# A change to a kernel

A Trainium2 kernel in raw Bass. Each change is traced through the code before it is run; then its result is given, and at the end why.

## The reference

~~~python
import numpy as np
import jax
import jax.numpy as jnp
def _softmax(x, axis=-1):
    return jax.nn.softmax(x, axis=axis)
def _gelu(x):
    return jax.nn.gelu(x, approximate=True)
def _silu(x):
    return jax.nn.silu(x)
def _sigmoid(x):
    return jax.nn.sigmoid(x)
def _layernorm(x, axis=-1, eps=1e-05):
    m = jnp.mean(x, axis=axis, keepdims=True)
    v = jnp.var(x, axis=axis, keepdims=True)
    return (x - m) / jnp.sqrt(v + eps)
def _scatter_add(tgt, idx, src, axis=0):
    return tgt.at[idx].add(src)
def _segment_sum(src, seg, n):
    return jax.ops.segment_sum(src, seg, n)
kernel_name = 'mk_gnn_preln_d2_gnn_r8_333e82'
def setup_inputs(seed: int=0):
    np.random.seed(seed)
    _w = jnp.asarray
    def _rec_inputs():
        import jax
        import jax.numpy as jnp
        _gk = jax.random.key(seed)
        x = -0.000202 + 1 * jax.random.normal(jax.random.fold_in(_gk, 1), (12500, 64), jnp.float32)
        _s = jax.random.randint(jax.random.fold_in(_gk, 2), (200000,), 0, 12500, jnp.int32)
        _d = jax.random.randint(jax.random.fold_in(_gk, 3), (200000,), 0, 12500, jnp.int32)
        _loop = jnp.arange(12500, dtype=jnp.int32)
        src = jnp.concatenate([_s, _d, _loop])
        dst = jnp.concatenate([_d, _s, _loop])
        _o = jnp.argsort(dst, stable=True)
        src = src[_o]
        dst = dst[_o]
        edge_attr_64 = -8.47137e-05 + 0.99988 * jax.random.normal(jax.random.fold_in(_gk, 12), (412500, 64), jnp.float32)
        return (x, src, dst, edge_attr_64)
    x, src, dst, edge_attr_64 = _rec_inputs()
    def _L0_gnn_setup():
        import jax, jax.numpy as jnp
        import numpy as np
        D = 64
        N_ATOMS = 12500
        N_BONDS = 187500
        def _gated_mlp(x, W1, b1, W2, b2, G1, g1, G2, g2):
            h = jax.nn.silu(x @ W1 + b1)
            h = jax.nn.silu(h @ W2 + b2)
            g = jax.nn.silu(x @ G1 + g1)
            g = jax.nn.sigmoid(g @ G2 + g2)
            return h * g
        key = jax.random.key(seed)
        ks = jax.random.split(key, 8)
        s = 1.0 / np.sqrt(D)
        return {'atom_features': jax.random.normal(ks[0], (N_ATOMS, D), jnp.float32), 'bond_features': jax.random.normal(ks[1], (N_BONDS, D), jnp.float32), 'W1': jax.random.normal(ks[2], (D, D), jnp.float32) * s, 'b1': jnp.zeros((D,), jnp.float32), 'W2': jax.random.normal(ks[3], (D, D), jnp.float32) * s, 'b2': jnp.zeros((D,), jnp.float32), 'G1': jax.random.normal(ks[4], (D, D), jnp.float32) * s, 'g1': jnp.zeros((D,), jnp.float32), 'G2': jax.random.normal(ks[5], (D, D), jnp.float32) * s, 'g2': jnp.zeros((D,), jnp.float32), 'bond_atom_indices': jax.random.randint(ks[6], (N_BONDS, 2), 0, N_ATOMS, jnp.int32)}
    _L0_gnn_all = _L0_gnn_setup()
    _L0_gnn_in = {k: v for k, v in _L0_gnn_all.items() if k in ('W1', 'b1', 'W2', 'b2', 'G1', 'g1', 'G2', 'g2')}
    del _L0_gnn_all
    def _L1_gnn_setup():
        import jax, jax.numpy as jnp
        import numpy as np
        N_NODES = 12500
        N_EDGES = 200000
        EMBED_DIM = 64
        NUM_HEADS = 4
        HEAD_DIM = EMBED_DIM // NUM_HEADS
        def mish(x):
            return x * jnp.tanh(jax.nn.softplus(x))
        key = jax.random.key(seed)
        ks = jax.random.split(key, 8)
        x = jax.random.normal(ks[0], (N_NODES, EMBED_DIM), dtype=jnp.float32)
        senders = jax.random.randint(ks[1], (N_EDGES,), 0, N_NODES, dtype=jnp.int32)
        receivers = jax.random.randint(ks[2], (N_EDGES,), 0, N_NODES, dtype=jnp.int32)
        sc = 1.0 / np.sqrt(EMBED_DIM)
        Ws = jax.random.normal(ks[3], (EMBED_DIM, NUM_HEADS, HEAD_DIM), dtype=jnp.float32) * sc
        bs = jnp.zeros((NUM_HEADS, HEAD_DIM), dtype=jnp.float32)
        Wr = jax.random.normal(ks[4], (EMBED_DIM, NUM_HEADS, HEAD_DIM), dtype=jnp.float32) * sc
        br = jnp.zeros((NUM_HEADS, HEAD_DIM), dtype=jnp.float32)
        aw = jax.random.normal(ks[5], (HEAD_DIM,), dtype=jnp.float32) * (1.0 / np.sqrt(HEAD_DIM))
        ab = jnp.zeros((1,), dtype=jnp.float32)
        return {'x': x, 'Ws': Ws, 'bs': bs, 'Wr': Wr, 'br': br, 'aw': aw, 'ab': ab, 'senders': senders, 'receivers': receivers}
    _L1_gnn_all = _L1_gnn_setup()
    _L1_gnn_in = {k: v for k, v in _L1_gnn_all.items() if k in ('Ws', 'bs', 'Wr', 'br', 'aw', 'ab')}
    del _L1_gnn_all
    return {'x': x, 'src': src, 'dst': dst, 'edge_attr_64': edge_attr_64, 'L0_gnn_W1': _L0_gnn_in['W1'], 'L0_gnn_b1': _L0_gnn_in['b1'], 'L0_gnn_W2': _L0_gnn_in['W2'], 'L0_gnn_b2': _L0_gnn_in['b2'], 'L0_gnn_G1': _L0_gnn_in['G1'], 'L0_gnn_g1': _L0_gnn_in['g1'], 'L0_gnn_G2': _L0_gnn_in['G2'], 'L0_gnn_g2': _L0_gnn_in['g2'], 'L1_gnn_Ws': _L1_gnn_in['Ws'], 'L1_gnn_bs': _L1_gnn_in['bs'], 'L1_gnn_Wr': _L1_gnn_in['Wr'], 'L1_gnn_br': _L1_gnn_in['br'], 'L1_gnn_aw': _L1_gnn_in['aw'], 'L1_gnn_ab': _L1_gnn_in['ab']}
def reference(x, src, dst, edge_attr_64, L0_gnn_W1, L0_gnn_b1, L0_gnn_W2, L0_gnn_b2, L0_gnn_G1, L0_gnn_g1, L0_gnn_G2, L0_gnn_g2, L1_gnn_Ws, L1_gnn_bs, L1_gnn_Wr, L1_gnn_br, L1_gnn_aw, L1_gnn_ab):
    import jax
    import jax.numpy as jnp
    def _L0_gnn_ref(atom_features, bond_features, W1, b1, W2, b2, G1, g1, G2, g2, bond_atom_indices):
        import jax, jax.numpy as jnp
        import numpy as np
        D = 64
        N_ATOMS = 12500
        N_BONDS = 187500
        def _gated_mlp(x, W1, b1, W2, b2, G1, g1, G2, g2):
            h = jax.nn.silu(x @ W1 + b1)
            h = jax.nn.silu(h @ W2 + b2)
            g = jax.nn.silu(x @ G1 + g1)
            g = jax.nn.sigmoid(g @ G2 + g2)
            return h * g
        messages = _gated_mlp(bond_features, W1, b1, W2, b2, G1, g1, G2, g2)
        recv = bond_atom_indices[:, 1]
        summed = jax.ops.segment_sum(messages, recv, num_segments=atom_features.shape[0])
        return atom_features + summed
    def _L1_gnn_ref(x, Ws, bs, Wr, br, aw, ab, senders, receivers):
        import jax, jax.numpy as jnp
        import numpy as np
        N_NODES = 12500
        N_EDGES = 200000
        EMBED_DIM = 64
        NUM_HEADS = 4
        HEAD_DIM = EMBED_DIM // NUM_HEADS
        def mish(x):
            return x * jnp.tanh(jax.nn.softplus(x))
        n = x.shape[0]
        s_proj = jnp.einsum('nf,fhd->nhd', x, Ws) + bs
        r_proj = jnp.einsum('nf,fhd->nhd', x, Wr) + br
        se = s_proj[senders]
        re = r_proj[receivers]
        logits = jnp.einsum('ehd,d->eh', mish(se + re), aw) + ab[0]
        lmax = jax.ops.segment_max(logits, receivers, num_segments=n)
        ex = jnp.exp(logits - lmax[receivers])
        denom = jax.ops.segment_sum(ex, receivers, num_segments=n)
        alpha = ex / denom[receivers]
        out = jax.ops.segment_sum(alpha[..., None] * se, receivers, num_segments=n)
        return out.reshape(n, -1)
    edge_index_t = jnp.stack([src, dst], axis=1)
    h = jnp.maximum(_layernorm(x, axis=-1), 0.0)
    x = x + _L0_gnn_ref(h, edge_attr_64, L0_gnn_W1, L0_gnn_b1, L0_gnn_W2, L0_gnn_b2, L0_gnn_G1, L0_gnn_g1, L0_gnn_G2, L0_gnn_g2, edge_index_t)
    h = jnp.maximum(_layernorm(x, axis=-1), 0.0)
    x = x + _L1_gnn_ref(h, L1_gnn_Ws, L1_gnn_bs, L1_gnn_Wr, L1_gnn_br, L1_gnn_aw, L1_gnn_ab, src, dst)
    return x
_drawn_inputs = setup_inputs
def setup_inputs(seed=0):
    import zlib
    import numpy as np
    out = dict(_drawn_inputs(seed))
    spreads = {'L0_gnn_b1': (0.0, 0.1),
     'L0_gnn_b2': (0.0, 0.1),
     'L0_gnn_g1': (0.0, 0.33),
     'L0_gnn_g2': (0.0, 0.1),
     'L1_gnn_bs': (0.0, 0.314),
     'L1_gnn_br': (0.0, 2.0)}
    factors = {'L1_gnn_Wr': 8.0, 'L1_gnn_aw': 5.338}
    for name, (base, spread) in spreads.items():
        noise = np.random.default_rng([zlib.crc32(name.encode()), seed]).standard_normal(out[name].shape)
        drawn = base * np.exp(spread * noise) if base else spread * noise
        out[name] = jnp.asarray(drawn.astype(out[name].dtype))
    for name, factor in factors.items():
        out[name] = (out[name] * factor).astype(out[name].dtype)
    return out
~~~

## The kernel

This version passes the check below. Parts that the changes do not touch are left out, as marked.

~~~python
import concourse.bass as bass
from concourse import mybir
from contextlib import ExitStack
# ... lines 4 to 9 stand in the diff
P = 128
N = 12500
F = 64
E = 412500
H = 4
HD = F // H
T = 4
CH = -(-E // (T * P))
RUN = CH * T
LAST = (E - (P - 1) * RUN) // T
E2 = E // 2
HB = 512
BLK = 2 * HB
J = BLK // P
NBLK = -(-E2 // BLK)
PAD_P = 86
PAD = (P * RUN - E) // PAD_P * F
NP, NJ = P, 98
NN = NP * NJ
JB = 7
JQ = (4, 3)
NS = NJ // JB
SR = 4
S1, S2, S3 = 75, 55, 100
Q = 3
NC = 102
ROW = F + 2 * H
HE = HD + 1
TA, B = 24, 3
CA = -(-RUN // TA)
TL = (RUN - (CA - 2) * TA) // 2
EARLY = 8
BEYOND = E2 + NBLK * BLK - P * RUN
GANG = 16
HALF = GANG // 2
PATTERN = [(0, 1), (1, 0), (1, 2)]
NPICK = len(PATTERN)
ROUND = 2
LEAD = 2
SHARE = [5, 5, 6]
SB = (CA // B - 3) // ROUND
PICKS = SB * NPICK + LEAD
COMING = [divmod(LEAD + k, NPICK) for k in range(NPICK)]
SP_ROWS = [(ahead, j, g) for ahead, j in COMING for g in range(SHARE[j])]
ACT_ROWS = [(ahead, j, h) for ahead, j in COMING for h in range(SHARE[j] * 2, P // HALF)]
SP_FIRST = [(0, j, g) for j in range(LEAD) for g in range(SHARE[j])]
ACT_FIRST = [(0, j, h) for j in range(LEAD) for h in range(SHARE[j] * 2, P // HALF)]
BIG = 1e30
EPS = 1e-5
def width(c):
    return TL if isinstance(c, int) and c >= CA - 2 else TA
def start(c):
    return (CA - 2) * TA + TL if isinstance(c, int) and c == CA - 1 else c * TA
# ... lines 63 to 66 left out
class Body:
# ... lines 68 to 75 left out
    def picks(self, b):
        if isinstance(self.s, int) and (self.s < 0 or self.chunk(b) == CA - 1):
# ... lines 78 to 81 left out
    def landed(self, b):
        if isinstance(self.s, int) and self.s < 0:
# ... lines 84 to 86 left out
        if isinstance(self.s, int) and self.chunk(b) >= CA - 2:
# ... lines 88 to 94 left out
def wait(eng, sem, value):
    if isinstance(value, int) and value <= 0:
# ... lines 97 to 105 left out
def edge_mlp(nc, R, A, D):
    with ExitStack() as ctx:
# ... lines 108 to 142 left out
        before = sb("before", [P, NJ])
# ... lines 144 to 200 left out
        keep_d = [D["keep"][s * E2:s * E2 + NBLK * BLK].rearrange("(c k) -> c k", k=BLK) for s in range(2)]
        whole_rows = (NBLK - 1) * BLK
        sums_d = [D["sums"][s * E2:s * E2 + whole_rows, :].rearrange("(c p j) f -> p c (j f)", p=P, j=J) for s in range(2)]
        TAIL = E2 - whole_rows
        def row(ap):
# ... lines 206 to 210 left out
        def _(sp):
            one = dict(allow_slow_non_contiguous=True)
            def load(c, b):
                sp.dma_start(edges[b][:, :].unsqueeze(1), edges_d[:, bass.ds(c, 1), :]).then_inc(loaded[b], 16)
            def load_keep(c, b):
                for s in range(2):
                    sp.dma_start(keepb[b][s * F:(s + 1) * F, :], keep_d[s][bass.ds(c, 1), :].to_broadcast([F, BLK])).then_inc(keep_in[b], 16)
            def store(c, b):
                for k in range(2):
                    sp.wait_ge(rows_ready[k], c + 1)
                for s in range(2):
                    sp.dma_start(sums_d[s][:, bass.ds(c, 1), :], rows[b][:, s, :, :].rearrange("p j f -> p (j f)").unsqueeze(1))\
                        .then_inc(stored[b], 16)
            def store_tail():
# ... lines 225 to 228 left out
                for s in range(2):
                    at = s * E2 + whole_rows
                    for p0, p1 in ((0, full // 16 * 16), (full // 16 * 16, full)):
                        sp.dma_start(D["sums"][at + p0 * J:at + p1 * J, :].rearrange("(p j) f -> p (j f)", j=J),
                                     rows[b][p0:p1, s, :, :].rearrange("p j f -> p (j f)")).then_inc(stored[b], 16)
                    sp.dma_start(D["sums"][at + full * J:at + TAIL, :].rearrange("(p j) f -> p (j f)", j=rest),
# ... lines 235 to 256 left out
            sp.dma_start(D["keep"][0:P * RUN].rearrange("(p k) -> p k", p=P), keep16[:, :]).then_inc(keep_out, 16)
            sp.dma_start(row(D["keep"][P * RUN:]), keep16[P - 1:P, RUN - BEYOND:RUN]).then_inc(keep_out, 16)
# ... lines 259 to 262 left out
            sp.dma_start(D["samples"], sample[:, :]).then_inc(sample_out, 16)
            sp.dma_start(D["firsts"].rearrange("(p a) -> p a", a=1), sample[:, 0:1], **one).then_inc(sample_out, 16)
            step(0, 0, first=True)
            sp.wait_ge(sample_out, 32)
            sp.dma_start(samples[:, :], row(D["firsts"]).to_broadcast([P, S1])).then_inc(samples_in, 16)
            sp.wait_ge(zeros_ready, 1)
            sp.dma_start(D["sums"][E:P * RUN, :].rearrange("(p k) f -> p (k f)", p=PAD_P), zeros[0:PAD_P, :]).then_inc(pads_out, 16)
# ... lines 270 to 281 left out
        def _(pe):
# ... lines 283 to 336 left out
        def _(act):
# ... lines 338 to 381 left out
            act.dma_start(mid[:, :], row(dst[E2 - 1:E2 + 1]).to_broadcast([P, 2])).then_inc(near_in, 16)
            act.dma_start(R["wsr"][:, 0:F], A["L1_gnn_Ws"].rearrange("f h d -> f (h d)")).then_inc(later_in, 16)
            act.dma_start(R["wsr"][:, F:2 * F], A["L1_gnn_Wr"].rearrange("f h d -> f (h d)")).then_inc(later_in, 16)
            act.dma_start(R["bsr"][:, 0:F], row(A["L1_gnn_bs"].rearrange("h d -> (h d)")).to_broadcast([P, F])).then_inc(later_in, 16)
            act.dma_start(R["bsr"][:, F:2 * F], row(A["L1_gnn_br"].rearrange("h d -> (h d)")).to_broadcast([P, F])).then_inc(later_in, 16)
            for h in range(H):
                act.dma_start(R["aw"][:, h * HD:(h + 1) * HD], row(A["L1_gnn_aw"]).to_broadcast([P, HD])).then_inc(later_in, 16)
            act.dma_start(R["ab"][:, :], row(A["L1_gnn_ab"]).to_broadcast([P, 1])).then_inc(later_in, 16)
# ... lines 390 to 404 left out
        def _(dve):
            def product(c, m):
                dve.wait_ge(gated, 4 * (c + 1))
                wait(dve, scanned, c - 1)
                nc.vector.scalar_tensor_tensor(msg[m % 2][:, :], gate[m][:, :], 1.0, value[m][:, :], ALU.add, ALU.mult).then_inc(msg_ready, 1)
            def scan(c, m, round, first=False):
# ... lines 411 to 416 left out
                nc.vector.tensor_tensor_scan(sums[m][:, :], keepb[m][:, :], msg[m % 2][:, :], carry, ALU.mult, ALU.add).then_inc(scanned, 1)
# ... lines 418 to 423 left out
            def count(rows, counts, q, size, n):
                cols = bass.ds(q * Q, Q)
                node = nid[:, cols].unsqueeze(2).to_broadcast([P, Q, size])
                wait(dve, counted, n - 1)
                nc.vector.tensor_tensor(below[:, :, 0:size], rows, node, ALU.is_le).then_inc(below_ready, 1)
# ... lines 429 to 431 left out
            def find_first(q, n):
                dve.wait_ge(samples_in, 16)
                count(samples[:, :].unsqueeze(1).to_broadcast([P, Q, S1]), count1, q, S1, n)
                nc.vector.tensor_scalar(block1[:, :], count1[:, bass.ds(q * Q, Q)], -1.0, 0.0, ALU.add, ALU.max).then_inc(block1_known, 1)
            def find_second(q, n):
# ... lines 437 to 439 left out
                nc.vector.tensor_scalar(less[:, :], count2[:, bass.ds(q * Q, Q)], -1.0, 0.0, ALU.add, ALU.max).then_inc(less_ready, 1)
                dve.wait_ge(less_ready, q + 1)
                nc.vector.scalar_tensor_tensor(block2[:, :], block1[:, :], float(S2), less[:, :], ALU.mult, ALU.add).then_inc(block2_known, 1)
# ... lines 443 to 452 left out
            def body(i, n, first=False, second=False, third=False):
                early = isinstance(i, int) and i == 0
# ... lines 455 to 466 left out
            do(nc.vector.tensor_scalar(g2[:, :], g2[:, :], 0.5, None, ALU.mult))
# ... lines 468 to 483 left out
            do(nc.vector.scalar_tensor_tensor(R["mhot"][:, :], R["mhot"][:, :], 0.5, fx[:, 0:1], ALU.mult, ALU.mult))
            do(nc.vector.tensor_tensor(R["onward"][:, :], dsti[:, RUN - 1:RUN], near[:, 1:2], ALU.is_equal))
            do(nc.vector.tensor_tensor(R["whole"][:, :], dsti[:, 0:1], dsti[:, RUN - 1:RUN], ALU.is_equal))
            do(nc.vector.tensor_tensor(R["whole"][:, :], R["whole"][:, :], R["onward"][:, :], ALU.mult))
# ... lines 488 to 500 left out
            do(nc.vector.scalar_tensor_tensor(count2[:, :], count1[:, :], float(S2), count2[:, :], ALU.mult, ALU.add))
            nc.vector.scalar_tensor_tensor(upto[:, :], count2[:, :], float(S3), count3[:, :], ALU.mult, ALU.add).then_inc(upto_ready, 1)
# ... lines 503 to 508 left out
            do(nc.vector.scalar_tensor_tensor(late[:, :], through, float(-(E + 1)), R["pres"][:, :], ALU.add, ALU.mult))
# ... lines 510 to 512 left out
            do(nc.vector.tensor_tensor(late[:, :], late[:, :], R["pres"][:, :], ALU.mult))
# ... lines 514 to 517 left out
            do(nc.vector.tensor_scalar(fx[:, 1:2], pid[:, :], float(RUN), float(RUN), ALU.mult, ALU.add))
            do(nc.vector.tensor_tensor(fx[:, 1:2], fx[:, 0:1], fx[:, 1:2], ALU.is_lt))
            do(nc.vector.tensor_tensor(fx[:, 1:2], fx[:, 1:2], R["cont"][:, :], ALU.mult))
            do(nc.vector.tensor_tensor(fx[:, 0:1], fx[:, 0:1], fx[:, 2:3], ALU.subtract))
            do(nc.vector.tensor_tensor(fx[:, 0:1], fx[:, 0:1], fx[:, 1:2], ALU.mult))
# ... lines 523 to 535 left out
        def _(pool):
            def fetch(q, rows, table, ids, known, sem):
                pool.wait_ge(known, q + 1)
                pool.sem_inc(turn, 1)
                for k in range(Q):
                    pool.indirect_dma_start(out=rows[:, k, :], out_offset=None, in_=table,
                                            in_offset=bass.IndirectOffsetOnAxis(ap=ids[:, k:k + 1], axis=0)).then_inc(sem, 16)
# ... lines 543 to 550 left out
            fetch(0, nodes2, D["samples"], block1, block1_known, nodes2_in)
            with pool.Fori(1, NQ) as q:
                fetch(q - 1, nodes3, blocks3, block2, block2_known, nodes3_in)
                fetch(q, nodes2, D["samples"], block1, block1_known, nodes2_in)
# ... lines 555 to 563 left out
def update_nodes(nc, R, A, D, gathered0):
    with ExitStack() as ctx:
# ... lines 566 to 610 left out
        sums_d = D["sums"]
        s_tab = D["s_proj"].rearrange("(j p) f -> p j f", p=P)
        @block.sync
        def _(sp):
# ... lines 615 to 620 left out
            for m in range(PICKS):
                column = A["src"][column_of(m)::RUN]
                even = column.shape[0] // GANG
                sp.dma_start(R["picks"][0:even, m, :], column[0:even * GANG].rearrange("(g q) -> g q", q=GANG), allow_slow_non_contiguous=True)\
                    .then_inc(picks_in, 16)
                if column.shape[0] < P:
                    sp.dma_start(R["picks"][even:even + 1, m, 0:GANG - 1], column[even * GANG:P - 1].rearrange("(g q) -> g q", g=1),
# ... lines 628 to 636 left out
        def _(pool):
            for j in range(NJ):
                pool.indirect_dma_start(out=agg[:, j, :], out_offset=None, in_=sums_d[0:P * RUN, :],
                                        in_offset=bass.IndirectOffsetOnAxis(ap=R["last"][:, j:j + 1], axis=0)).then_inc(agg_in[j // JB], 16)
            for k in range(NS):
                pool.wait_ge(sr_ready, k + 1)
                for m in range(JB):
                    j = k * JB + m
                    pool.indirect_dma_start(out=sums_d, out_offset=bass.IndirectOffsetOnAxis(ap=R["start"][:, j:j + 1], axis=0),
# ... lines 646 to 648 left out
            for k in range(EARLY):
                pool.indirect_dma_start(out=R["se0"][:, k, :], out_offset=None, in_=D["s_proj"],
                                        in_offset=bass.IndirectOffsetOnAxis(ap=R["src"][:, k:k + 1], axis=0)).then_inc(gathered0, 16)
# ... lines 652 to 654 left out
        def _(pe):
# ... lines 656 to 668 left out
        def _(act):
# ... lines 670 to 692 left out
        def _(dve):
            do = Order(dve, chain)
            wide = [P, JB, F]
            def center(k):
                base = R["base"][:, k * JB:(k + 1) * JB, :]
                dve.wait_ge(agg_in[k], 16 * JB)
                do(nc.vector.scalar_tensor_tensor(base, agg[:, k * JB:(k + 1) * JB, :], 0.5, base, ALU.mult, ALU.add))
                do(nc.vector.tensor_reduce(mu, base, AX, ALU.add))
                do(nc.vector.tensor_scalar(mu, mu, 1.0 / F, None, ALU.mult))
# ... lines 702 to 705 left out
            def scale(k):
                dve.wait_ge(std_h, k + 1)
                do(nc.vector.reciprocal(st[:, :], std[:, :]))
                do(nc.vector.tensor_tensor(xc, xc, st[:, :].unsqueeze(2).to_broadcast(wide), ALU.mult))
# ... lines 710 to 723 left out
            nc.vector.memset(R["picks"][:, :, :], 0).then_inc(padded, 1)
# ... lines 725 to 729 left out
            do(nc.vector.tensor_scalar(mean, mean, 1.0 / F, None, ALU.mult))
# ... lines 731 to 737 left out
            for cols in pairs:
                do(nc.vector.tensor_tensor(wide_x, x[:, cols, :], spread(half_ps[:, F + cols.start:F + cols.stop]), ALU.subtract))
                do(nc.vector.tensor_tensor(wide_x, wide_x, spread(var[:, cols]), ALU.mult))
                do(nc.vector.scalar_tensor_tensor(x[:, cols, :], wide_x, 0.0, x[:, cols, :], ALU.max, ALU.add))
            column = dve.value_load(R["mcol"][0:1, 0:1], min_val=0, max_val=NJ - 1)
            dve.wait_ge(half_in_ps, 1)
            crossing = R["base"][:, bass.ds(column, 1), :]
            do(nc.vector.scalar_tensor_tensor(crossing, half_ps[:, 0:F].unsqueeze(1), R["mhot"][:, :], crossing, ALU.mult, ALU.add))
# ... lines 746 to 752 left out
def attention(nc, R, A, D, gathered0):
    with ExitStack() as ctx:
# ... lines 755 to 782 left out
        heads = sb("heads", [P, F])
        fetched = [sb(f"fetched{j}", [P, F]) for j in range(NPICK)]
        rows = [sb(f"arows{b}", [P, TA, ROW]) for b in range(B)]
        held_ps, work_ps = ps("held_ps", [P, 4 * 512]), ps("work_ps", [P, 4 * 512])
        ex_bank = held_ps[:, 3 * 512:3 * 512 + H * TA]
        def rneg(w):
            return held_ps[:, 0:F * w].rearrange("p (f t) -> p f t", t=w)
        def act_ps(w):
            return work_ps[:, 0:F * w].rearrange("p (f t) -> p f t", t=w)
        def num(w):
            return work_ps[:, 0:H * HE * w].rearrange("p (h e t) -> p h e t", h=H, e=HE)
        def ex_ps(w):
            return ex_bank[:, 0:H * w].rearrange("p (h t) -> p h t", h=H)
        def weighted(w):
            return wse[:, :, :, :].rearrange("p h e t -> p (h e t)")[:, 0:H * HE * w].rearrange("p (h e t) -> p h e t", h=H, e=HE)
        fetched_in = [sem(f"fetched_in{j}") for j in range(NPICK)]
        placed = sem("placed")
        heads_in = sem("heads_in")
        heads_out = sem("heads_out")
        prepared = sem("prepared")
        idx_ready = sem("idx_ready")
        turn = sem("turn")
        act_turn = sem("act_turn")
        sp_turn = sem("sp_turn")
        gathered = [gathered0] + [sem(f"agathered{b}") for b in range(1, B)]
        rs_in = [sem(f"rs_in{b}") for b in range(B)]
        keepf_ready = sem("keepf_ready")
        kneg_ready = sem("kneg_ready")
        rnew_ready = sem("rnew_ready")
        carried = sem("carried")
        held = sem("held")
        rlast_ready = sem("rlast_ready")
        z_ready = sem("z_ready")
        mish_steps = sem("mish_steps")
        r_ready = sem("r_ready")
        chain = sem("chain")
        exin_ready = sem("exin_ready")
        ex_ready = sem("ex_ready")
        dec_ready = sem("dec_ready")
        decf_ready = sem("decf_ready")
        se_used = sem("se_used")
        summed = sem("summed")
        rows_ready = sem("rows_ready")
        state_out = sem("state_out")
        stored = [sem(f"astored{b}") for b in range(B)]
# ... lines 828 to 833 stand in the diff
            def load(c, b):
                w = width(c)
                sp.dma_start(rs[b][:, 0:w, :].rearrange("p k f -> p (k f)"), rs_d[:, bass.ds(start(c) * F, w * F)]).then_inc(rs_in[b], 16)
            def store(c, b):
# ... lines 838 to 854 stand in the diff
                    c = at.chunk(b)
                    if not last:
                        sp.wait_ge(carried, c + 1)
                        load(c + B, b)
                    if not (first and b < 2):
                        store(c - 2, (b + 1) % B)
                    if first:
                        fetch(0, part(SP_FIRST, b, B))
                    elif not whole:
                        fetch(at.s, part(SP_ROWS, at.u * B + b, ROUND * B))
            sp.wait_ge(heads_in, 16)
            sp.dma_start(D["sums"][0:P * RUN, :].rearrange("(p k) f -> p k f", p=P)[:, 0:1, :], heads[:, :].unsqueeze(1)).then_inc(heads_out, 16)
            load(1, 1)
# ... lines 868 to 873 stand in the diff
                    body(Body(s, u))
            body(LAST_TWO[0])
            body(LAST_TWO[1], last=True)
            store(CA - 2, (CA - 2) % B)
            store(CA - 1, (CA - 1) % B)
            for b in range(B):
                sp.wait_ge(stored[b], 16 * NI)
        @block.gpsimd
        def _(pool):
            def gather(at, b):
                c, first = at.chunk(b), at is FIRST
                if not first:
                    pool.wait_ge(se_used, c - B + 1)
                    pool.wait_ge(idx_ready, c - B + 1)
                    pool.sem_inc(turn, 1)
                node = R["src"][:, b * TA:(b + 1) * TA] if first else idx[b][:, :]
                for k in range(EARLY if first and b == 0 else 0, TA - 1 if at.picks(b) else width(c)):
                    pool.indirect_dma_start(out=se[b][:, k, :], out_offset=None, in_=D["s_proj"],
                                            in_offset=bass.IndirectOffsetOnAxis(ap=node[:, k:k + 1], axis=0)).then_inc(gathered[b], 16)
            pool.indirect_dma_start(out=heads[:, :], out_offset=None, in_=D["sums"][0:P * RUN, :],
                                    in_offset=bass.IndirectOffsetOnAxis(ap=R["head"][:, :], axis=0)).then_inc(heads_in, 16)
            for b in range(B):
                gather(FIRST, b)
            with pool.Fori(0, SB) as s:
                for u in range(ROUND):
                    for b in range(B):
                        gather(Body(s, u), b)
            for at in LAST_TWO:
                for b in range(B):
                    gather(at, b)
            for b in range(B):
                pool.wait_ge(gathered[b], LAST_TWO[1].landed(b))
        @block.scalar
        def _(act):
            def spread_keep(c, b):
                w = width(c)
                keep_c = keep[:, bass.ds(start(c), w)]
                nc.scalar.activation(rneg(w), keep_c.unsqueeze(1).to_broadcast([P, F, w]), ACT.Copy).then_inc(keepf_ready, 1)
                nc.scalar.activation(narrow(knegf[b], w), keep_c.unsqueeze(1).to_broadcast([P, H, w]), ACT.Copy, bias=-BIG, scale=BIG)\
                    .then_inc(kneg_ready, 1)
            def index(c, b):
                w = width(c)
                nc.scalar.activation(idx[b][:, 0:w], R["src"][:, bass.ds(start(c), w)], ACT.Copy).then_inc(idx_ready, 1)
            def tanh(c, b):
                w = width(c)
                act.wait_ge(z_ready, c + 1)
                wait(act, r_ready, c)
                nc.scalar.activation(narrow(t1, w), narrow(z[b], w), ACT.Tanh, scale=0.5).then_inc(mish_steps, 1)
            def mish_head(c, b):
                t = narrow(t1, width(c))
                act.wait_ge(mish_steps, c * 3 + 1)
                nc.scalar.activation(t, t, ACT.Square, bias=1.0, scale=-1.0).then_inc(mish_steps, 1)
                act.wait_ge(mish_steps, c * 3 + 2)
                nc.scalar.activation(t, t, ACT.Ln, bias=1.0, scale=0.25).then_inc(mish_steps, 1)
            def mish_tail(c):
# ... lines 929 to 935 stand in the diff
                    if h == SHARE[j] * 2 and not (isinstance(m, int) and m < NPICK):
# ... lines 937 to 946 stand in the diff
                elif isinstance(at.s, int) and at.s == SB:
                    lots = [[] for b in range(B)]
                else:
                    lots = [part(ACT_ROWS, at.u * B + b, ROUND * B) for b in range(B)]
                ahead_s = 0 if at is FIRST else at.s
                for b in range(B):
                    c, first = at.chunk(b), at is FIRST
                    b1, b2 = (b + 1) % B, (b + 2) % B
                    w = width(c)
                    mish_tail(c)
                    if not last:
                        act.wait_ge(gathered[b], at.landed(b))
                        index(c + B, b)
                    fetch(ahead_s, lots[b][0:2])
                    act.wait_ge(exin_ready, c + 1)
                    if not (last and b + 1 >= B):
                        act.wait_ge(z_ready, c + 2)
                    nc.scalar.activation(ex_bank[:, 0:H * w], exin[:, 0:H * w], ACT.Exp).then_inc(ex_ready, 1)
                    nc.scalar.activation(dec[:, 0:H * w + H], decin[:, 0:H * w + H], ACT.Exp).then_inc(dec_ready, 1)
                    act.wait_ge(dec_ready, c + 1)
                    nc.scalar.activation(num(w), dec[:, 0:H * w].rearrange("p (h t) -> p h t", h=H).unsqueeze(2).to_broadcast([P, H, HE, w]),
                                         ACT.Copy).then_inc(decf_ready, 1)
                    if not first:
                        act.wait_ge(stored[b], at.i * 16)
                    nc.scalar.activation(rows[b][:, 0:w, H * HE:ROW], narrow(mx[b], w).rearrange("p h t -> p t h"), ACT.Copy).then_inc(rows_ready, 1)
                    if not (last and b + 1 >= B):
                        tanh(c + 1, b1)
                    if not (last and b + 2 >= B):
                        act.wait_ge(se_used, c + 1)
                        spread_keep(c + 2, b2)
                    ahead, _ = at.after(b + 2)
                    if not (last and b + 2 >= B) and ahead.picks(b2):
                        j = PATTERN.index((ahead.u, b2))
                        act.wait_ge(fetched_in[j], ahead.s * (16 * P) + 16 * P)
                        nc.scalar.activation(se[b2][:, TA - 1, :], fetched[j][:, :], ACT.Copy).then_inc(placed, 1)
                    if not (last and b + 1 >= B):
                        mish_head(c + 1, b1)
                    fetch(ahead_s, lots[b][2:])
                    act.wait_ge(summed, c + 1)
                    nc.scalar.activation(rows[b][:, 0:w, 0:H * HE], num(w).rearrange("p h e t -> p t (h e)"), ACT.Copy).then_inc(rows_ready, 1)
            act.sem_inc(placed, NPICK)
            act.wait_ge(prepared, 1)
            spread_keep(0, 0)
            act.wait_ge(z_ready, 1)
            spread_keep(1, 1)
# ... lines 992 to 1000 left out
        def _(dve):
            flat = lambda x: x.rearrange("p f t -> p (f t)")
            STEP = 15
            def receivers(at, b, more=True):
# ... lines 1005 to 1010 left out
                nc.vector.scalar_tensor_tensor(new, hold, 1.0, rs[b][:, 0:w, :].rearrange("p k f -> p f k"),
                                               ALU.subtract, ALU.mult).then_inc(rnew_ready, 1)
                dve.wait_ge(rnew_ready, c + 1)
                wait(dve, rlast_ready, c)
                nc.vector.scalar_tensor_tensor(new[:, :, 0], rs[b][:, 0, :], km1[:, bass.ds(c, 1)], rlast[:, :], ALU.mult, ALU.add)\
                    .then_inc(carried, 1)
                dve.wait_ge(carried, c + 1)
                nc.vector.tensor_tensor_scan(held_ps[:, 0:F * w], held_ps[:, 0:F * w], flat(new), 0.0, ALU.mult, ALU.add)\
                    .then_inc(held, 1)
                dve.wait_ge(held, c + 1)
                if more:
                    nc.vector.tensor_scalar(rlast[:, :], hold[:, :, w - 1], keep0[:, bass.ds(c + 1, 1)], None, ALU.mult).then_inc(rlast_ready, 1)
            def add_senders(at, b):
# ... lines 1024 to 1026 left out
                dve.wait_ge(gathered[b], at.landed(b))
                if at.picks(b):
                    dve.wait_ge(placed, at.pick(b) + (NPICK + 1))
                nc.vector.tensor_tensor(narrow(z[b], w), se[b][:, 0:w, :].rearrange("p k f -> p f k"), rneg(w), ALU.subtract).then_inc(z_ready, 1)
            def body(at, last=False):
                for b in range(B):
                    c, before = at.chunk(b), (b + 2) % B
                    w, ago = width(c), width(c - 1)
                    end = narrow(mx[before], ago)[:, :, ago - 1]
                    mish, lgs, lgs_b, kneg, top, sums = act_ps(w), narrow(lg, w), narrow(lgb, w), narrow(knegf[b], w), narrow(mx[b], w), weighted(w)
                    steps, fade, exs = step[:, 0:H * w], decin[:, 0:H * w], ex_ps(w)
                    do = Order(dve, chain, c * STEP + PREP)
                    dve.wait_ge(r_ready, c + 1)
                    do(nc.vector.scalar_tensor_tensor(mish, mish, 0.5, narrow(z[b], w), ALU.subtract, ALU.mult))
                    do(nc.vector.tensor_tensor(mish, mish, R["aw"][:, :].unsqueeze(2).to_broadcast([P, F, w]), ALU.mult))
                    do(nc.vector.tensor_reduce(lgs, mish.rearrange("p (h d) t -> p h t d", h=H), AX, ALU.add))
                    do(nc.vector.tensor_scalar(lgs_b, lgs, R["ab"][:, :], None, ALU.add))
                    do(nc.vector.scalar_tensor_tensor(lgs_b[:, :, 0], end, kn0[:, bass.ds(c, 1)], lgs_b[:, :, 0],
                                                      ALU.add, ALU.max))
                    dve.wait_ge(kneg_ready, c + 1)
                    if at is not FIRST:
                        dve.wait_ge(rows_ready, (c - B) * 2 + 2)
                    do(nc.vector.tensor_tensor_scan(flat(top), flat(kneg), flat(lgs_b), 0.0, ALU.add, ALU.max))
                    do(nc.vector.tensor_tensor(steps[:, 1:], flat(top)[:, 0:H * w - 1], flat(kneg)[:, 1:], ALU.add))
                    do(nc.vector.tensor_tensor(fade, steps, flat(top), ALU.subtract))
                    do(nc.vector.scalar_tensor_tensor(decin[:, H * w:H * w + H], end, kn0[:, bass.ds(c, 1)], top[:, :, 0],
                                                      ALU.add, ALU.subtract))
                    do(nc.vector.scalar_tensor_tensor(exin[:, 0:H * w], flat(lgs), R["ab"][:, :], flat(top), ALU.add, ALU.subtract))
                    dve.sem_inc(exin_ready, 1)
                    if not (last and b + 1 >= B):
                        add_senders(at, b + 1)
                    dve.wait_ge(ex_ready, c + 1)
                    do(nc.vector.tensor_copy(sums[:, :, HD, :], exs))
                    nc.vector.tensor_tensor(sums[:, :, 0:HD, :], se[b][:, 0:w, :].rearrange("p k (h d) -> p h d k", h=H),
                                            exs.unsqueeze(2).to_broadcast([P, H, HD, w]), ALU.mult).then_inc(se_used, 1)
                    dve.wait_ge(dec_ready, c + 1)
                    do(nc.vector.tensor_tensor(tmp[:, :, :], nlast[:, :, :], dec[:, H * w:H * w + H].unsqueeze(2).to_broadcast([P, H, HE]), ALU.mult))
                    dve.wait_ge(se_used, c + 1)
                    do(nc.vector.tensor_tensor(sums[:, :, :, 0], sums[:, :, :, 0], tmp[:, :, :], ALU.add))
                    dve.wait_ge(decf_ready, c + 1)
                    do(nc.vector.tensor_tensor_scan(work_ps[:, 0:H * HE * w], work_ps[:, 0:H * HE * w],
                                                    sums.rearrange("p h e t -> p (h e t)"), 0.0, ALU.mult, ALU.add))
                    do(nc.vector.tensor_copy(nlast[:, :, :], num(w)[:, :, :, w - 1]))
                    dve.sem_inc(summed, 1)
                    assert do.n == STEP, do.n
# ... lines 1072 to 1077 stand in the diff
            do(nc.vector.tensor_copy(keep0[:, CA - 1:CA], keep[:, start(CA - 1):start(CA - 1) + 1]))
            do(nc.vector.tensor_scalar(km1[:, :], keep0[:, :], -1.0, None, ALU.add))
            do(nc.vector.tensor_scalar(kn0[:, :], km1[:, :], BIG, None, ALU.mult))
            do(nc.vector.memset(keep[:, 0:(CA - 1) * TA:TA], 0.0))
            do(nc.vector.memset(keep[:, start(CA - 1):start(CA - 1) + 1], 0.0))
            do(nc.vector.tensor_scalar(R["aw"][:, :], R["aw"][:, :], 2.0, None, ALU.mult))
            do(nc.vector.memset(rlast[:, :], 0.0))
            do(nc.vector.memset(nlast[:, :, :], 0.0))
            do(nc.vector.memset(mx[B - 1][:, :, :], -BIG))
            do(nc.vector.memset(step[:, 0:1], -BIG))
            dve.sem_inc(prepared, 1)
            PREP = do.n
            receivers(FIRST, 0)
            add_senders(FIRST, 0)
            receivers(FIRST, 1)
            body(FIRST)
            with dve.Fori(0, SB) as s:
                for u in range(ROUND):
                    body(Body(s, u))
            body(LAST_TWO[0])
            body(LAST_TWO[1], last=True)
            nc.vector.tensor_copy(R["state"][:, 0:H * HE], nlast[:, :, :].rearrange("p h e -> p (h e)")).then_inc(state_out, 1)
            nc.vector.tensor_copy(R["state"][:, H * HE:ROW], narrow(mx[(CA - 1) % B], TL)[:, :, TL - 1]).then_inc(state_out, 1)
            dve.wait_ge(state_out, 2)
def finish(nc, R, A, D, out, ABW=F + H):
    with ExitStack() as ctx:
        def sb(name, shape, dt=f32):
            return ctx.enter_context(nc.sbuf_tensor(name, shape, dt))
        def ps(name, shape):
            return ctx.enter_context(nc.psum_tensor(name, shape, f32))
        def sem(name):
            return ctx.enter_context(nc.semaphore(name))
        drop = sb("drop", [P, H])
        drop_t = sb("drop_t", [H, P])
        mx_t = sb("mx_t", [H, P + 1])
        mio = sb("mio", [P, 2, H])
        e = sb("e", [P, 2, H])
        add = sb("add", [P, ABW])
        mul = sb("mul", [P, ABW])
        mul_t = sb("mul_t", [ABW, P])
        cin_t = sb("fcin_t", [ABW, P + 1])
        cin = sb("cin", [P, ABW])
        got = sb("fgot", [P, ROW])
        mt = sb("mt", [P, H])
        q = [sb(f"q{b}", [NP, JB, ROW]) for b in range(2)]
# ... lines 1123 to 1140 left out
        def _(sp):
            with sp.Fori(0, NS // 2) as i:
                for b in range(2):
                    sp.wait_ge(res_ready, i * 2 + b + 1)
                    sp.dma_start(out_v[:, bass.ds((i * 2 + b) * JB, JB), :], res[b][:, :, :]).then_inc(out_done[b], 16)
# ... lines 1146 to 1148 left out
        def _(pool):
            at = lambda ap: bass.IndirectOffsetOnAxis(ap=ap, axis=0)
            pool.indirect_dma_start(out=got[:, :], out_offset=None, in_=D["states"], in_offset=at(R["mend"][:, :])).then_inc(got_in, 16)
            pool.wait_ge(mended, 1)
            pool.indirect_dma_start(out=D["states"], out_offset=at(R["mend"][:, :]), in_=got[:, :], in_offset=None).then_inc(mended_out, 16)
            pool.wait_ge(mended_out, 16)
            for k in range(NS):
                wait(pool, taken, k - 1)
                for m in range(JB):
                    pool.indirect_dma_start(out=q[k % 2][:, m, :], out_offset=None, in_=D["states"],
                                            in_offset=at(R["end"][:, k * JB + m:k * JB + m + 1])).then_inc(gathered[k % 2], 16)
        @block.tensor
        def _(pe):
# ... lines 1162 to 1174 left out
        def _(act):
# ... lines 1176 to 1179 left out
        def _(dve):
# ... lines 1181 to 1187 left out
            nc.vector.tensor_scalar(drop[:, :], R["whole"][:, :].to_broadcast([P, H]), -1.0, BIG, ALU.add, ALU.mult).then_inc(pe_do[0], 1)
# ... lines 1189 to 1198 left out
            do(nc.vector.tensor_scalar(e[:, 0, :], e[:, 0, :], R["whole"][:, :], None, ALU.mult))
            do(nc.vector.tensor_scalar(e[:, 1, :], e[:, 1, :], R["onward"][:, :], None, ALU.mult))
            do(nc.vector.tensor_copy(by_head(mul[:, :]), heads_wide(e[:, 0, :])))
            nc.vector.tensor_tensor(by_head(add[:, :]), by_head(R["state"][:, 0:ABW]), heads_wide(e[:, 1, :]), ALU.mult).then_inc(pe_do[2], 1)
            dve.wait_ge(pe_did[2], 1)
            do(nc.vector.tensor_copy(mul_t[:, :], b_ps[0:ABW, 0:P]))
            nc.vector.tensor_tensor_scan(cin_t[:, 1:P + 1], mul_t[:, :], a_ps[0:ABW, 0:P], 0.0, ALU.mult, ALU.add).then_inc(pe_do[3], 1)
# ... lines 1206 to 1212 left out
            do(nc.vector.tensor_scalar(e[:, 1, :], e[:, 1, :], R["cont"][:, :], None, ALU.mult))
            do(nc.vector.tensor_tensor(by_head(got[:, 0:ABW]), by_head(got[:, 0:ABW]), heads_wide(e[:, 0, :]), ALU.mult))
            do(nc.vector.tensor_tensor(by_head(cin[:, :]), by_head(cin[:, :]), heads_wide(e[:, 1, :]), ALU.mult))
            nc.vector.tensor_tensor(got[:, 0:ABW], got[:, 0:ABW], cin[:, :], ALU.add).then_inc(mended, 1)
            for k in range(NS):
# ... lines 1218 to 1221 left out
                do(nc.vector.tensor_tensor(inv[:, :, :], inv[:, :, :], R["pres"][:, cols].unsqueeze(2).to_broadcast([NP, JB, H]), ALU.mult))
                wait(dve, out_done[b], k // 2 * 16)
                nc.vector.tensor_tensor(res[b][:, :, :].rearrange("n j (h d) -> n j h d", h=H),
                                        q_v[:, :, :, 0:HD],
                                        inv[:, :, :].unsqueeze(3).to_broadcast([NP, JB, H, HD]), ALU.mult).then_inc(taken, 1)
                dve.wait_ge(taken, k + 1)
                nc.vector.tensor_tensor(res[b][:, :, :], res[b][:, :, :], R["base"][:, cols, :], ALU.add).then_inc(res_ready, 1)
def gnn_program(nc, A, out):
    D = {
        "keep": nc.dram_tensor("keep", [E2 + NBLK * BLK], bf16).ap(),
        "samples": nc.dram_tensor("samples", [S1, S2], i32).ap(),
        "firsts": nc.dram_tensor("firsts", [S1], i32).ap(),
        "sums": nc.dram_tensor("sums", [P * RUN + NN, F], f32).ap(),
        "states": nc.dram_tensor("states", [P * RUN, ROW], f32).ap(),
        "s_proj": nc.dram_tensor("s_proj", [NN, F], f32).ap(),
    }
    with ExitStack() as ctx:
        shapes = {
# ... lines 1240 to 1244 left out
            "half_state": ([F, P], f32), "picks": ([P // GANG, PICKS, GANG], i32), "se0": ([P, TA, F], f32), "onward": ([P, 1], f32),
            "whole": ([P, 1], f32), "state": ([P, ROW], f32),
        }
        R = {k: ctx.enter_context(nc.sbuf_tensor(f"r_{k}", s, d)) for k, (s, d) in shapes.items()}
        edge_mlp(nc, R, A, D)
        gathered0 = ctx.enter_context(nc.semaphore("agathered0"))
        update_nodes(nc, R, A, D, gathered0)
        attention(nc, R, A, D, gathered0)
        finish(nc, R, A, D, out)
_INS = ["x", "src", "dst", "edge_attr_64", "L0_gnn_W1", "L0_gnn_b1", "L0_gnn_W2", "L0_gnn_b2", "L0_gnn_G1", "L0_gnn_g1",
        "L0_gnn_G2", "L0_gnn_g2", "L1_gnn_Ws", "L1_gnn_bs", "L1_gnn_Wr", "L1_gnn_br", "L1_gnn_aw", "L1_gnn_ab"]
def kernel(**inputs):
# ... lines 1257 to 1261 left out
    for name in _INS:
        a = np.ascontiguousarray(inputs[name])
        if name == "x":
            a = np.ascontiguousarray(np.pad(a, ((0, NN - N), (0, 0))).reshape(NJ, P, F).transpose(1, 0, 2)).reshape(P, NJ * F)
# ... lines 1266 to 1269 left out
    out = nc.dram_tensor("out_0", (NN, F), f32, kind="ExternalOutput").ap()
    gnn_program(nc, args, out)
    rows = run_bass_kernel_spmd(nc, [arrays], core_ids=[0]).results[0]["out_0"]
    return np.ascontiguousarray(rows.reshape(P, NJ, F).transpose(1, 0, 2)).reshape(NN, F)[:N]
~~~

## The check

Each version is built for the chip and then run in the instruction-level simulator with its race detector on. The run must end, and the outputs must be finite and agree with the reference within bounds. A version can fail by a data race, a semaphore race, a deadlock, NaN or inf, wrong values, a read of memory that it has not written, or a refusal by the build. The simulator fills memory that was never written with NaN and refuses most reads of bytes that still belong to an earlier tile.

## Change 1, to the kernel above

~~~diff
--- before.py
+++ after.py
@@ -4,6 +4,7 @@
 f32 = mybir.dt.float32
 bf16 = mybir.dt.bfloat16
 i32 = mybir.dt.int32
+u8 = mybir.dt.uint8
 ALU = mybir.AluOpType
 ACT = mybir.ActivationFunctionType
 AX = mybir.AxisListType.X
@@ -828,6 +829,7 @@
         block = ctx.enter_context(nc.Block(no_gpsimd_drain=True))
         NI = CA // B
         rs_d = D["sums"][0:P * RUN, :].rearrange("(p k) f -> p (k f)", p=P)
+        s_bytes = D["s_proj"].rearrange("n f -> (n f)").bitcast(u8).rearrange("(a n) -> a n", a=1)
         st_d = D["states"][0:P * RUN, :].rearrange("(p k) f -> p (k f)", p=P)
         @block.sync
         def _(sp):
@@ -838,17 +840,19 @@
                 sp.wait_ge(rows_ready, (c + 1) * 2)
                 w = width(c)
                 sp.dma_start(st_d[:, bass.ds(start(c) * ROW, w * ROW)], rows[b][:, 0:w, :].rearrange("p k f -> p (k f)")).then_inc(stored[b], 16)
-            nodes = [sp.alloc_register(f"node{g}") for g in range(GANG)]
+            def registers(name):
+                return [sp.alloc_register(f"{name}_{q}") for q in range(GANG)]
             def fetch(s, pieces):
                 for ahead, j, g in pieces:
                     m = (s + ahead) * NPICK + j
                     if g == 0 and not (isinstance(m, int) and m < NPICK):
                         sp.wait_ge(placed, m + 1)
                         sp.sem_inc(sp_turn, 1)
+                    nodes = registers(f"row{'' if isinstance(s, int) else 's'}{ahead}_{j}_{g}")
                     sp.reg_load(nodes, R["picks"][g:g + 1, bass.ds(m, 1), :].rearrange("a i q -> a (i q)"))
                     for q in range(GANG):
-                        node = sp.snap(nodes[q], min_val=0, max_val=NN - 1)
-                        sp.dma_start(fetched[j][g * GANG + q:g * GANG + q + 1, :], D["s_proj"][bass.ds(node, 1), :]).then_inc(fetched_in[j], 16)
+                        at = sp.snap(nodes[q], donate=True, min_val=0, max_val=(NN - 1) * 4 * F)
+                        sp.dma_start(fetched[j][g * GANG + q:g * GANG + q + 1, :].bitcast(u8), s_bytes[:, bass.ds(at, 4 * F)]).then_inc(fetched_in[j], 16)
             def body(at, last=False):
                 first, whole = at is FIRST, at.s == SB if isinstance(at.s, int) else False
                 for b in range(B):
@@ -868,6 +872,7 @@
             load(2, 2)
             sp.wait_ge(heads_out, 16)
             load(0, 0)
+            sp.wait_ge(prepared, 1)
             body(FIRST)
             with sp.Fori(0, SB) as s:
                 for u in range(ROUND):
@@ -929,7 +934,8 @@
                 act.wait_ge(mish_steps, c * 3 + 3)
                 wait(act, rows_ready, c * 2)
                 nc.scalar.activation(act_ps(width(c)), narrow(t1, width(c)), ACT.Exp, scale=-1.0).then_inc(r_ready, 1)
-            nodes = [act.alloc_register(f"own_node{g}") for g in range(HALF)]
+            def registers(name):
+                return [act.alloc_register(f"{name}_{q}") for q in range(HALF)]
             def fetch(s, pieces):
                 for ahead, j, h in pieces:
                     m = (s + ahead) * NPICK + j
@@ -937,10 +943,11 @@
                         act.wait_ge(placed, m + 1)
                         act.sem_inc(act_turn, 1)
                     g, q0 = h // 2, h % 2 * HALF
+                    nodes = registers(f"own{'' if isinstance(s, int) else 's'}{ahead}_{j}_{h}")
                     act.reg_load(nodes, R["picks"][g:g + 1, bass.ds(m, 1), q0:q0 + HALF].rearrange("a i q -> a (i q)"))
                     for q in range(HALF):
-                        node = act.snap(nodes[q], min_val=0, max_val=NN - 1)
-                        act.dma_start(fetched[j][h * HALF + q:h * HALF + q + 1, :], D["s_proj"][bass.ds(node, 1), :]).then_inc(fetched_in[j], 16)
+                        at = act.snap(nodes[q], donate=True, min_val=0, max_val=(NN - 1) * 4 * F)
+                        act.dma_start(fetched[j][h * HALF + q:h * HALF + q + 1, :].bitcast(u8), s_bytes[:, bass.ds(at, 4 * F)]).then_inc(fetched_in[j], 16)
             def body(at, last=False):
                 if at is FIRST:
                     lots = [part(ACT_FIRST, b, B) for b in range(B)]
@@ -1072,6 +1079,7 @@
                     if not (last and b + 2 >= B):
                         receivers(at, b + 2, more=not (last and b + 2 == B - 1))
             do = Order(dve, chain)
+            do(nc.vector.tensor_scalar(R["picks"][:, :, :], R["picks"][:, :, :], 4 * F, None, ALU.mult))
             do(nc.vector.memset(keep[:, 0:1], 0.0))
             do(nc.vector.tensor_copy(keep[:, 1:RUN], R["keep16"][:, 1:RUN]))
             do(nc.vector.tensor_copy(keep0[:, 0:CA - 1], keep[:, 0:(CA - 1) * TA:TA]))
~~~

### Trace

1. The diff, hunk by hunk.
 - `u8` is a new dtype name at module level.
 - `s_bytes` is a DRAM view of `D["s_proj"]`: `[12544, 64]` f32 flattened, bitcast to bytes and shaped `[1, 3211264]`.
 - SP `fetch`: the 16 shared registers become 16 fresh ones per piece. The snap is donated, with maximum `(NN - 1) * 4 * F`. The source becomes a 256-byte slice, and the destination row of `fetched[j]` is bitcast to u8.
 - SP gains `sp.wait_ge(prepared, 1)` before `body(FIRST)`.
 - ACT `fetch` gets the same rewrite, with 8 registers per piece.
 - DVE gains an in-place multiply of `R["picks"]` by 256 as the first `do`.

2. Constants.
 - CH = ceil(412500/512) = 806, RUN = 3224, CA = ceil(3224/24) = 135, NI = 45.
 - SB = (45 - 3)//2 = 21, and PICKS = 21*3 + 2 = 65.
 - `R["picks"]` is `[8, 65, 16]` i32, 1040 elements on each of 8 partitions.

3. Is the scaled value exact? The Trainium skill's page on VectorE says integer operands are converted to fp32 and are exact only below 2^24. The largest id is 12499, giving 3199744, and the declared bound 12543*256 = 3211008 is also below 16777216. Each product is an integer with a short significand, so the int32 write returns it unchanged. Padding left by `memset(R["picks"][:, :, :], 0)` stays 0.

4. Is the operand legal? The instruction is a `tensor_scalar` on DVE, with SBUF source and destination identical and an immediate scalar. Input and output overlap exactly rather than partially, so the two-port split writes each half only where it was read. The scalar is the Python integer 256 where neighbouring calls pass floats. Since an instruction immediate is fp32, 256 is representable. Nothing printed shows it refused.

5. Who writes `picks` before the multiply?
 - The memset increments `padded`. SP's column loads increment `picks_in`, all inside `update_nodes`; the lines that wait on `picks_in` are left out.
 - In the old code both ACT and SP read the tile in `attention`, which is a later `nc.Block`. DVE now reads it in that same later block.
 - Does anything order DVE there? The DVE preamble already reads `R["keep16"]` and `R["aw"]`, loaded by DMA in an earlier block with no wait here, so the block boundary carries that ordering for DVE. `picks` relies on the same boundary, and the left-out SP wait stands before it. No printed line contradicts this.

6. Can a register load see an unscaled value?
 - SP: `sp.wait_ge(prepared, 1)` stands just before `body(FIRST)`. The earlier SP instructions in the block (head writeback, three loads) do not touch `picks`. The first `reg_load` is inside `fetch(0, part(SP_FIRST, 0, 3))`, after the wait.
 - ACT: `act.wait_ge(prepared, 1)` precedes `spread_keep(0, 0)`. The calls to ACT's body are in lines left out, but they follow the printed preamble, which ends at `spread_keep(1, 1)`. The first fetch is therefore behind the wait too.
 - DVE: `dve.sem_inc(prepared, 1)` follows fourteen `do` calls now. A bare increment is not completion of the preceding engine instruction, so the question is whether the multiply has finished. It is the first link of `chain`, thirteen links before the increment. `Order`'s body is left out, but its use is a counted chain on one semaphore, so later links follow the first link's completion.

7. Does the extra `do` upset counts? `PREP = do.n` is taken after the preamble, so it becomes 14. Bodies start at `c * STEP + PREP`: 14 for c = 0, 29 for c = 1, 14 + 134*15 = 2024 for c = 134. `assert do.n == STEP` concerns the body's own fifteen calls and is untouched. No printed wait compares `chain` with a literal.

8. Could the new SP wait hang? The DVE preamble waits only on its own chain; its first waits on loads come afterwards, in `receivers(FIRST, 0)`. Nothing before `prepared` needs SP's `body(FIRST)`. Loads 0, 1 and 2 are issued before the wait, and `prepared` is never decremented, so two engines can watch it. ACT's `placed` seed of 3 also precedes its own wait. No cycle.

9. Are the byte ranges right? For node n the source is bytes [256n, 256n + 256), which is row n of 64 f32. At the declared maximum it is [3211008, 3211264), ending exactly at the view's end. `fetched[j][r:r+1, :]` is `[1, 64]` f32, hence `[1, 256]` u8. Both sides have 256 contiguous bytes and one dtype, so there is no cast, which HWDGE could not do. The DMA page has the engine count divide the slowest non-unit dim. Each completion still adds 16.

10. Are the fetch counts kept?
 - For j = 0, SP takes g = 0..4 with 16 rows each, rows 0..79. ACT takes h = 10..15 with 8 rows each, rows 80..127. That is 128 rows and 2048 on `fetched_in[0]`, matching `ahead.s * (16 * P) + 16 * P`.
 - For j = 2, SP takes 6*16 = 96 rows and ACT takes h = 12..15, the remaining 32.
 - `g, q0 = h // 2, h % 2 * HALF` is unchanged: h = 11 reads partition 5, columns 8..15, rows 88..95.

11. Do register names repeat?
 - SP in FIRST (integer s): `row0_0_0` to `row0_1_4`, ten pieces. In the loop, s is a runtime value and the prefix is `rows`. COMING is (0,2), (1,0), (1,1), giving 6 + 5 + 5 = 16 pieces split over `u * B + b` = 0..5, each met once.
 - ACT has 6 + 6 pieces in FIRST and 4 + 6 + 6 in the loop, with prefixes `own` and `owns`.
 - The last two bodies have s = 21 = SB, so SP's `whole` and ACT's empty lots skip the fetch. Every name is unique.

12. Are there too many registers? SP creates 26*16 = 416 by name and ACT 28*8 = 224. The old code called `snap` once per row without donation, the same 416 and 224 snapped values, plus 16 and 8 base registers. Each donated register dies at its single `dma_start`, so about 16 are live at once, where formerly the base and the copy could coexist. The Trainium skill does not say how many registers an engine has. No printed line shows the demand rising.

13. Could donation make a value stale? Each piece loads its own registers, then snaps them, then issues. On the next loop trip the same registers are reloaded by the same in-order sequencer after their DMAs were issued. Sharing one set with donation would have been hazardous; `registers(...)` inside the piece loop closes that. The local `at` in `fetch` does not touch the parameter `at` of `body`, since the functions have separate scopes.

14. Does anyone still use `picks` as row ids? `at.picks(b)` is a method. Pool gathers use `R["src"]` and `idx`. Only the two rewritten fetches read the tile, both with byte offsets.

15. Weighing. Arithmetic, bounds, counts and ordering all agree. The riskiest new access is SP's `reg_load` of the freshly scaled tile, closed by `sp.wait_ge(prepared, 1)`. The residual doubt is builder handling of many donated registers, which would show as a refusal. The forecast is a pass.

Verdict before the run: it passes the check (chance of passing: 85 in 100).

### Result

The version passed the check.

## Why change 1 passed

A near version produced NaN or inf:

~~~text
NonfiniteError: fetched0 has 31 nan elements, 0.37841796875%
~~~

From that version to this one (the hunks that bear on the fault; 3 others are left out):

~~~diff
--- before.py
+++ after.py
@@ -829,4 +830,5 @@
         NI = CA // B
         rs_d = D["sums"][0:P * RUN, :].rearrange("(p k) f -> p (k f)", p=P)
+        s_bytes = D["s_proj"].rearrange("n f -> (n f)").bitcast(u8).rearrange("(a n) -> a n", a=1)
         st_d = D["states"][0:P * RUN, :].rearrange("(p k) f -> p (k f)", p=P)
         @block.sync
@@ -846,9 +849,9 @@
                         sp.wait_ge(placed, m + 1)
                         sp.sem_inc(sp_turn, 1)
-                    nodes = [sp.alloc_register(f"node{s if isinstance(s, int) else 'loop'}_{ahead}_{j}_{g}_{q}") for q in range(GANG)]
+                    nodes = registers(f"row{'' if isinstance(s, int) else 's'}{ahead}_{j}_{g}")
                     sp.reg_load(nodes, R["picks"][g:g + 1, bass.ds(m, 1), :].rearrange("a i q -> a (i q)"))
                     for q in range(GANG):
-                        node = sp.snap(nodes[q], donate=True, min_val=0, max_val=(NN - 1) * 4 * F)
-                        sp.dma_start(fetched[j][g * GANG + q:g * GANG + q + 1, :].bitcast(mybir.dt.uint8), D["s_proj"].rearrange("n f -> (n f)").bitcast(mybir.dt.uint8).rearrange("(a n) -> a n", a=1)[:, bass.ds(node, 4 * F)]).then_inc(fetched_in[j], 16)
+                        at = sp.snap(nodes[q], donate=True, min_val=0, max_val=(NN - 1) * 4 * F)
+                        sp.dma_start(fetched[j][g * GANG + q:g * GANG + q + 1, :].bitcast(u8), s_bytes[:, bass.ds(at, 4 * F)]).then_inc(fetched_in[j], 16)
             def body(at, last=False):
                 first, whole = at is FIRST, at.s == SB if isinstance(at.s, int) else False
@@ -870,4 +873,5 @@
             sp.wait_ge(heads_out, 16)
             load(0, 0)
+            sp.wait_ge(prepared, 1)
             body(FIRST)
             with sp.Fori(0, SB) as s:
@@ -939,9 +944,9 @@
                         act.sem_inc(act_turn, 1)
                     g, q0 = h // 2, h % 2 * HALF
-                    nodes = [act.alloc_register(f"own{s if isinstance(s, int) else 'loop'}_{ahead}_{j}_{h}_{q}") for q in range(HALF)]
+                    nodes = registers(f"own{'' if isinstance(s, int) else 's'}{ahead}_{j}_{h}")
                     act.reg_load(nodes, R["picks"][g:g + 1, bass.ds(m, 1), q0:q0 + HALF].rearrange("a i q -> a (i q)"))
                     for q in range(HALF):
-                        node = act.snap(nodes[q], donate=True, min_val=0, max_val=(NN - 1) * 4 * F)
-                        act.dma_start(fetched[j][h * HALF + q:h * HALF + q + 1, :].bitcast(mybir.dt.uint8), D["s_proj"].rearrange("n f -> (n f)").bitcast(mybir.dt.uint8).rearrange("(a n) -> a n", a=1)[:, bass.ds(node, 4 * F)]).then_inc(fetched_in[j], 16)
+                        at = act.snap(nodes[q], donate=True, min_val=0, max_val=(NN - 1) * 4 * F)
+                        act.dma_start(fetched[j][h * HALF + q:h * HALF + q + 1, :].bitcast(u8), s_bytes[:, bass.ds(at, 4 * F)]).then_inc(fetched_in[j], 16)
             def body(at, last=False):
                 if at is FIRST:
@@ -1075,4 +1080,5 @@
                         receivers(at, b + 2, more=not (last and b + 2 == B - 1))
             do = Order(dve, chain)
+            do(nc.vector.tensor_scalar(R["picks"][:, :, :], R["picks"][:, :, :], 4 * F, None, ALU.mult))
             do(nc.vector.memset(keep[:, 0:1], 0.0))
             do(nc.vector.tensor_copy(keep[:, 1:RUN], R["keep16"][:, 1:RUN]))
~~~

The rewrite turns a pick from a row number into a byte offset: `s_bytes[:, bass.ds(at, 4 * F)]` indexes bytes, so each id must be multiplied by 256. The line that keeps this right is `nc.vector.tensor_scalar(R["picks"][:, :, :], R["picks"][:, :, :], 4 * F, None, ALU.mult)`. The Trainium skill's page on VectorE says integers are exact only below 2^24; the bound 12543 * 256 = 3211008 lies under that. Node n then reads bytes 256n to 256n + 255, exactly its row.

The near version has the byte view but neither the multiply nor `sp.wait_ge(prepared, 1)`. Its raw id went in as a byte offset, so node 12499 read bytes 12499 to 12754, inside rows 48 and 49. Ids not divisible by 4 splice bytes of neighbouring floats. Likely some splices have an all-ones exponent, which gives the message's "31 nan elements": 31 of 128 * 64 = 8192 is 0.37841796875%. The other elements are not NaN, but wrong unless the id is 0.

The multiply in turn needs its readers held back: SP by the added wait, ACT by the existing `act.wait_ge(prepared, 1)`. No run of a version with the multiply but without SP's wait is shown. The deciding rule comes from the code: a byte view takes byte offsets.

On a chip. No chip run of this version is shown, and a pass in the simulator leaves that open.

The trace in hindsight. The forecast was right. Steps 3, 6 and 9 decided it: exact product, readers behind `prepared`, and a 256-byte window that is row n. Step 14 is false in "Only the two rewritten fetches read the tile": the new DVE multiply reads `R["picks"]` as well, before them. Step 5 is unsupported where it has `R["keep16"]` loaded by DMA: the printed DMAs only store `keep16` to `D["keep"]`, and of the two tiles only `R["aw"]` is seen loaded. The other numbers recount correctly, among them 14 `do` calls, 2024, 2048, 416 and 224.

Steps 5, 6 and 11 rested partly on left-out lines: the wait on `picks_in`, the body of `Order`, and the values in `LAST_TWO`. Step 12's count of live registers and step 13's hazard of a shared donated set were guesses. The pass settles that the builder accepts the integer scalar, the u8 views and the donated registers, and that the simulator finds no race on `picks`.

To carry over. When an indexed DRAM view is bitcast to bytes, check that every stored index is scaled to bytes exactly once, below 2^24 if VectorE does it, and that each engine loading the indices waits for the scaling.
